# A change to a kernel

A Trainium2 kernel in raw Bass. Each change is traced through the code before it is run; then its result is given, and at the end why.

## The inputs

The reference program's inputs, by name, type and shape:

~~~text
dense_ctx: float32 [1024, 16]
ids: int32 [1024, 39]
tbl_0: float32 [12500, 16]
tbl_1: float32 [12500, 16]
tbl_2: float32 [125000, 16]
tbl_3: float32 [12500, 16]
tbl_4: float32 [1000, 16]
tbl_5: float32 [1250, 16]
tbl_6: float32 [1250, 16]
tbl_7: float32 [12500, 16]
tbl_8: float32 [1250, 16]
tbl_9: float32 [12500, 16]
tbl_10: float32 [125000, 16]
tbl_11: float32 [125000, 16]
tbl_12: float32 [12500, 16]
tbl_13: float32 [1000, 16]
tbl_14: float32 [125000, 16]
tbl_15: float32 [125000, 16]
tbl_16: float32 [125000, 16]
tbl_17: float32 [1000, 16]
tbl_18: float32 [125000, 16]
tbl_19: float32 [1250, 16]
tbl_20: float32 [1250, 16]
tbl_21: float32 [12500, 16]
tbl_22: float32 [1000, 16]
tbl_23: float32 [1000, 16]
tbl_24: float32 [1000, 16]
tbl_25: float32 [1000, 16]
tbl_26: float32 [12500, 16]
tbl_27: float32 [125000, 16]
tbl_28: float32 [1250, 16]
tbl_29: float32 [125000, 16]
tbl_30: float32 [1000, 16]
tbl_31: float32 [1250, 16]
tbl_32: float32 [1000, 16]
tbl_33: float32 [12500, 16]
tbl_34: float32 [12500, 16]
tbl_35: float32 [12500, 16]
tbl_36: float32 [1250, 16]
tbl_37: float32 [1250, 16]
tbl_38: float32 [125000, 16]
W_top1: float32 [400, 512]
b_top1: float32 [512]
W_top2: float32 [512, 256]
b_top2: float32 [256]
W_top3: float32 [256, 1]
L0_rec_f0: float32 [1521, 128]
L0_rec_f1: float32 [4992, 128]
L0_rec_f2: float32 [4992, 128]
~~~

## The kernel

This version passes the check below.

~~~python
import concourse.bass as bass
from concourse import mybir
from contextlib import ExitStack
FP32 = mybir.dt.float32
F32R = mybir.dt.float32r
I32 = mybir.dt.int32
ALU = mybir.AluOpType
ACT = mybir.ActivationFunctionType
AX = mybir.AxisListType
B, F, D, H = 1024, 39, 16, 128
N1, N2, ND = 512, 256, 16
P = 128
BLK_B = P // D
TILE_B = 4 * BLK_B
QUADS = B // P
TILES, BLOCKS = 4, 16
COLS = 4 * P
REP = 3
FX = F + 1
KPART = REP * F
SHIFTS = F // 2 + 1
PAIRK = (SHIFTS + REP - 1) // REP
LAST_ROWS = (SHIFTS - REP * (PAIRK - 1)) * F
X_AT = 320
X_LOADS, WIDE_STORES, DIAG_LOADS = 1, 2, BLK_B
PIECES = 10
A_PIECES = [0, 2, 4, 6, 8]
D_PIECES = [1, 3, 5, 7, 9]
D_OPS = sum(min(4, F - 4 * q) for q in D_PIECES)
PARTS = 4 * len(A_PIECES)
WARM_UP = 14
TREE = 3
BANKS = 4
S_PAIR = [3 + 4 * k for k in range(PAIRK)]
S_HIGH = [x + 1 for x in S_PAIR]
S_LOW = [x + 2 for x in S_PAIR]
S_SUM = [x + 7 for x in S_PAIR]
S_XBANK = 1
S_X = 17
G_LAG = 3
G_STEP = {10 * n + 32: (0, n) for n in range(4, BLOCKS - G_LAG)}
G_STEP.update({49: (0, 0), 53: (0, 1), 60: (0, 2), 64: (0, 3), 2: (1, 13), 12: (1, 14), 22: (1, 15)})
L3_STEP = 4
S_L3 = range(39, 39 + (F + L3_STEP - 1) // L3_STEP)
S_L3_COPY = 49
S_H1 = range(79, 79 + N1 // P)
S_RELU1 = range(83, 85)
S_H2 = range(86, 86 + N2 // P)
S_RELU2 = 88
S_Y = 119
Q_HALVE, Q_FINISH = 7, 8
CURS = 3
FIELDS = 4
GATHERS = (F + FIELDS - 1) // FIELDS
WIDE = F + 20
def rows_of(k):
    return KPART if k < PAIRK - 1 else LAST_ROWS
def g_made(u, at):
    late = [s for s, (back, _) in G_STEP.items() if s < at and (back == 0 or u > 0)]
    return max(0, u * BLOCKS - G_LAG) + len(late)
def x_turned(u, at):
    return min(QUADS * TILES, u * TILES + 1 + len([i for i in range(TILES) if 4 * PIECES * i + S_X <= at]))
def cin_kernel(nc, t, out):
    ctx = ExitStack()
    with ctx:
        def sb(name, shape, dt=FP32):
            return ctx.enter_context(nc.sbuf_tensor(name, shape, dt))
        def bank(name):
            return ctx.enter_context(nc.psum_tensor(name, [P, 512], FP32))
        def sem(name):
            return ctx.enter_context(nc.semaphore(name))
        ident = sb("ident", [P, P])
        w0_hi = sb("w0_hi", [KPART, PAIRK, H], F32R)
        w0_lo = sb("w0_lo", [KPART, PAIRK, H], F32R)
        w1_hi = sb("w1_hi", [P, F * H], F32R)
        w1_lo = sb("w1_lo", [P, F * H], F32R)
        w2 = sb("w2", [P, F, H])
        wt1 = sb("wt1", [P, 4, N1])
        wt2 = sb("wt2", [P, N1 // P, N2])
        wt3 = sb("wt3", [P, N2 // P])
        bt1 = sb("bt1", [P, N1 // P])
        bt2 = sb("bt2", [P, N2 // P])
        dense = sb("dense", [P, B])
        ids = sb("ids", [P, B // TILE_B, GATHERS], I32)
        first_row = sb("first_row", [P, GATHERS], I32)
        rows = [sb(f"rows{i}", [P, GATHERS], I32) for i in range(2)]
        emb = [sb(f"emb{i}", [P, GATHERS, D]) for i in range(2)]
        x_cols = [sb(f"x_cols{i}", [P, 4, FX]) for i in range(TILES)]
        x_rep = [sb(f"x_rep{i}", [KPART, COLS]) for i in range(2)]
        partners = [sb(f"partners{i}", [KPART, PAIRK, COLS]) for i in range(2)]
        pairs_hi = [sb(f"pairs_hi{i}", [KPART, COLS], F32R) for i in range(2)]
        pairs_lo = [sb(f"pairs_lo{i}", [KPART, COLS], F32R) for i in range(2)]
        cur1_hi = [sb(f"cur1_hi{i}", [P, COLS], F32R) for i in range(2)]
        cur1_lo = [sb(f"cur1_lo{i}", [P, COLS], F32R) for i in range(2)]
        parts = [sb(f"parts{i}", [P, PARTS, H]) for i in range(2)]
        tails = [sb(f"tails{i}", [P, 4, H]) for i in range(2)]
        cur2 = [sb(f"cur2_{i}", [P, H]) for i in range(CURS)]
        x_diag = [sb(f"x_diag{i}", [P, 4, BLK_B, FX]) for i in range(2)]
        G = sb("G", [P, TILES, FX, TILE_B])
        sum1 = sb("sum1", [P, B])
        h1 = sb("h1", [P, N1 // P, P])
        h2 = sb("h2", [P, N2 // P, P])
        sum2, sum3 = h2[:, 0, :], h2[:, 1, :]
        y = sum1[0:1, :]
        pieces = [bank(f"pieces{i}") for i in range(BANKS)]
        x_bank = bank("x_bank")
        pairs = bank("pairs")
        cur1_bank = bank("cur1_bank")
        gx_bank = bank("gx_bank")
        x_turns = [gx_bank[:, X_AT + j * F:X_AT + (j + 1) * F] for j in range(4)]
        h_sums = [cur1_bank[:, m * P:(m + 1) * P] for m in range(N1 // P)]
        h1_last = [pieces[m][:, 0:P] for m in range(N1 // P)]
        h2_last = [pairs[:, m * P:(m + 1) * P] for m in range(N2 // P)]
        w0_raw = partners[1][:, 0:2, :].rearrange("p j c -> p (j c)")[:, 0:PAIRK * H].rearrange(
            "p (k m) -> p k m", m=H)
        w0_swapped = partners[1][:, 2:4, :].rearrange("p j c -> p (j c)")[:, 0:PAIRK * H].rearrange(
            "p (k m) -> p k m", m=H)
        w1_raw = [(parts[i][:, 0:n, :], slice(i * PARTS * H, (i * PARTS + n) * H))
                  for i, n in ((0, PARTS), (1, F - PARTS))]
        shift_rows = G[0:KPART].rearrange("p t f b -> p (t f b)")[:, 0:PAIRK * KPART].rearrange(
            "p (k r) -> p k r", r=KPART)
        first_banks = pieces + [x_bank, pairs, gx_bank]
        first_pairs = partners[0]
        x_wide = t["x_wide"]
        const_loaded = sem("const_loaded")
        w0_loaded = sem("w0_loaded")
        w1_loaded = [sem(f"w1_loaded{i}") for i in range(2)]
        top_loaded = sem("top_loaded")
        ids_loaded = sem("ids_loaded")
        first_row_loaded = sem("first_row_loaded")
        zeros_set = sem("zeros_set")
        w0_summed = sem("w0_summed")
        w0_hi_ready = sem("w0_hi_ready")
        w0_lo_ready = sem("w0_lo_ready")
        w1_hi_ready = sem("w1_hi_ready")
        w1_lo_ready = sem("w1_lo_ready")
        gathered = [sem(f"gathered{i}") for i in range(2)]
        rows_ready = sem("rows_ready")
        ones_set = sem("ones_set")
        x_rep_loaded = [sem(f"x_rep_loaded{i}") for i in range(2)]
        transposed = sem("transposed")
        x_cols_ready = sem("x_cols_ready")
        x_bank_ready = sem("x_bank_ready")
        first_partners = sem("first_partners")
        rows_stored = sem("rows_stored")
        wide_stored = sem("wide_stored")
        partners_loaded = [sem(f"partners_loaded{i}") for i in range(2)]
        pairs_ready = sem("pairs_ready")
        pairs_hi_ready = sem("pairs_hi_ready")
        pairs_lo_ready = sem("pairs_lo_ready")
        pairs_used = sem("pairs_used")
        cur1_hi_ready = sem("cur1_hi_ready")
        cur1_lo_ready = sem("cur1_lo_ready")
        sum1_ready = sem("sum1_ready")
        l2d_ready = sem("l2d_ready")
        l2a_ready = sem("l2a_ready")
        acc_done = sem("acc_done")
        prod_done = sem("prod_done")
        tree_done = sem("tree_done")
        halved = sem("halved")
        cur2_ready = sem("cur2_ready")
        diag_cleared = sem("diag_cleared")
        x_diag_loaded = [sem(f"x_diag_loaded{i}") for i in range(2)]
        g_ready = sem("g_ready")
        g_copied = sem("g_copied")
        l3_ready = sem("l3_ready")
        l3_copied = sem("l3_copied")
        h1_ready = sem("h1_ready")
        h1_copied = sem("h1_copied")
        h2_ready = sem("h2_ready")
        h2_copied = sem("h2_copied")
        y_ready = sem("y_ready")
        y_copied = sem("y_copied")
        out_stored = sem("out_stored")
        block = ctx.enter_context(nc.Block())
        def wait(eng, s, value):
            if not isinstance(value, int) or value > 0:
                eng.wait_ge(s, value)
        def value(eng, v):
            if not isinstance(v, int):
                eng.compute_val(v)
            return v
        def over_quads(eng, quad):
            for u in range(QUADS):
                quad(u, u == 0, u == QUADS - 1)
        @block.sync
        def _(sp):
            sp.dma_start(ids[:], t["ids"]).then_inc(ids_loaded, 16)
            sp.dma_start(first_row[:], t["first_row"]).then_inc(first_row_loaded, 16)
            sp.dma_start(ident[:], t["ident"]).then_inc(const_loaded, 16)
            whole = KPART * (PAIRK - 1)
            sp.dma_start(w0_raw[:, 0:PAIRK - 1, :],
                         t["w0"][0:whole, :].rearrange("(k p) m -> p k m", p=KPART)).then_inc(w0_loaded, 16)
            sp.dma_start(w0_raw[0:LAST_ROWS, PAIRK - 1, :], t["w0"][whole:, :]).then_inc(w0_loaded, 16)
            sp.dma_start(w0_swapped[F:KPART, 0, :], t["w0_swapped"][0:KPART - F, :]).then_inc(w0_loaded, 16)
            sp.dma_start(w0_swapped[:, 1:PAIRK - 1, :], t["w0_swapped"][KPART - F:whole - F, :].rearrange(
                "(k p) m -> p k m", p=KPART)).then_inc(w0_loaded, 16)
            sp.dma_start(w0_swapped[0:LAST_ROWS, PAIRK - 1, :], t["w0_swapped"][whole - F:, :]
                         ).then_inc(w0_loaded, 16)
            for (part, cols), loaded in zip(w1_raw, w1_loaded):
                sp.dma_start(part, t["w1"][cols, :].rearrange("(f g) m -> g f m", g=H)).then_inc(loaded, 16)
            sp.dma_start(shift_rows, t["shift_rows"]).then_inc(const_loaded, 16)
            def store_tile(tile, i):
                gathers = value(sp, (tile - i % 2) * GATHERS * 8 + GATHERS * 16)
                flat = x_wide[bass.ds(tile, 1), :, :]
                src = emb[i % 2]
                sp.wait_ge(gathered[i % 2], gathers)
                whole = bass.AP(flat.tensor, flat.offset, [[D, P], [FIELDS * COLS, GATHERS], [1, D]])
                sp.dma_start(whole, src[:]).then_inc(rows_stored, 16)
                some = bass.AP(flat.tensor, flat.offset + (F + 1) * COLS, [[D, (FIELDS - 1) * TILE_B], [1, D]])
                sp.dma_start(some, src[TILE_B:P, 0, :]).then_inc(wide_stored, 16)
                more = bass.AP(flat.tensor, flat.offset + (F + FIELDS) * COLS, [[D, P], [FIELDS * COLS, 4], [1, D]])
                sp.dma_start(more, src[:, 1:5, :]).then_inc(wide_stored, 16)
            def load_x(tile, i):
                wait(sp, pairs_ready, (tile - 1) * PAIRK)
                wait(sp, x_cols_ready, tile - 1)
                sp.wait_ge(rows_stored, (tile + 1) * 16)
                first = x_wide[bass.ds(tile, 1), 0:F, :].rearrange("o r c -> (o r) c")
                for r in range(REP):
                    sp.dma_start(x_rep[i % 2][r * F:(r + 1) * F, :], first).then_inc(x_rep_loaded[i % 2], 16)
                sp.wait_ge(wide_stored, (tile + 1) * WIDE_STORES * 16)
            def load_partners(tile, i):
                if tile == 2:
                    sp.wait_ge(pairs_lo_ready, PAIRK)
                for r in range(REP):
                    steps = len(range(r, SHIFTS, REP))
                    first = x_wide[bass.ds(tile, 1), r:r + F, :].rearrange("o r c -> (o r) c")
                    src = bass.AP(first.tensor, first.offset, [[COLS, F], [REP * COLS, steps], [1, COLS]])
                    sp.dma_start(partners[i % 2][r * F:(r + 1) * F, 0:steps, :], src
                                 ).then_inc(partners_loaded[i % 2], 16)
            def load_diag(tile, i):
                turned, used = value(sp, tile + 1), value(sp, (tile - 1) * 4)
                sp.wait_ge(x_cols_ready, turned)
                wait(sp, g_ready, used)
                for b in range(BLK_B):
                    at = slice(b * D, (b + 1) * D)
                    sp.dma_start(x_diag[i % 2][at, :, b, :], x_cols[i][at]).then_inc(x_diag_loaded[i % 2], 16)
            store_tile(0, 0)
            load_x(0, 0)
            store_tile(1, 1)
            load_x(1, 1)
            sp.wait_ge(w0_lo_ready, 1)
            load_partners(1, 1)
            sp.wait_ge(diag_cleared, 2)
            load_diag(0, 0)
            def quad(u, first, last):
                for i in range(TILES):
                    tile, ahead = u * TILES + i, not (last and i >= TILES - 2)
                    if ahead:
                        store_tile(tile + 2, (i + 2) % TILES)
                        load_x(tile + 2, (i + 2) % TILES)
                        load_partners(tile + 2, (i + 2) % TILES)
                    if not (last and i == TILES - 1):
                        load_diag(tile + 1, (i + 1) % TILES)
                    if first and i == 0:
                        load_top()
            def load_top():
                sp.dma_start(w2[:], t["w2"].rearrange("(f g) m -> g f m", g=H)).then_inc(top_loaded, 16)
                sp.dma_start(wt1[:], t["wt1"].rearrange("(k p) n -> p k n", p=P)).then_inc(top_loaded, 16)
                sp.dma_start(wt2[:], t["wt2"].rearrange("(k p) n -> p k n", p=P)).then_inc(top_loaded, 16)
                sp.dma_start(wt3[:], t["wt3"]).then_inc(top_loaded, 16)
                sp.dma_start(bt1[:], t["bt1"]).then_inc(top_loaded, 16)
                sp.dma_start(bt2[:], t["bt2"]).then_inc(top_loaded, 16)
                sp.dma_start(dense[:], t["dense"]).then_inc(top_loaded, 16)
            over_quads(sp, quad)
            sp.wait_ge(y_copied, QUADS)
            sp.dma_start(out, y).then_inc(out_stored, 16)
            sp.wait_ge(out_stored, 16)
        @block.gpsimd
        def _(pool):
            def find_rows(tile, i):
                wait(pool, gathered[i % 2], value(pool, (tile - i % 2) * GATHERS * 8))
                wait(pool, rows_stored, (tile - 1) * 16)
                wait(pool, wide_stored, (tile - 1) * WIDE_STORES * 16)
                pool.tensor_tensor(rows[i % 2][:], ids[:, bass.ds(tile, 1), :].rearrange("p o j -> p (o j)"),
                                   first_row[:], ALU.add).then_inc(rows_ready, 1)
                pool.wait_ge(rows_ready, value(pool, tile + 1))
            def gather(tile, i, j):
                pool.indirect_dma_start(
                    emb[i % 2][:, j, :], None, t["table"],
                    bass.IndirectOffsetOnAxis(ap=rows[i % 2][:, j:j + 1], axis=0)).then_inc(gathered[i % 2], 16)
            def add_parts(u, n):
                g, v, out4 = u * BLOCKS + n, parts[n % 2], tails[n % 2]
                pool.wait_ge(prod_done, (g + 1) * len(A_PIECES))
                pool.wait_ge(acc_done, (g + 1) * D_OPS)
                pool.tensor_tensor(v[:, 0:8], v[:, 0:8], v[:, 8:16], ALU.add).then_inc(tree_done, 1)
                pool.wait_ge(tree_done, g * TREE + 1)
                pool.tensor_tensor(v[:, 0:4], v[:, 0:4], v[:, 4:8], ALU.add).then_inc(tree_done, 1)
                wait(pool, cur2_ready, g - 1)
                pool.wait_ge(tree_done, g * TREE + 2)
                pool.tensor_tensor(out4[:], v[:, 0:4], v[:, 16:20], ALU.add).then_inc(tree_done, 1)
            for i in range(TILES):
                pool.memset(x_cols[i][:, :, F:FX], 1.0).then_inc(ones_set, 1)
            pool.wait_ge(ids_loaded, 16)
            pool.wait_ge(first_row_loaded, 16)
            for tile in range(2):
                find_rows(tile, tile)
                for j in range(GATHERS):
                    gather(tile, tile, j)
            for i in range(2):
                pool.memset(x_diag[i][:], 0.0).then_inc(diag_cleared, 1)
            find_rows(2, 2)
            for j in range(GATHERS):
                gather(2, 2, j)
            find_rows(3, 3)
            def quad(u, first, last):
                for n in range(BLOCKS):
                    i, k = n // 4, n % 4
                    tile = u * TILES + i + 3
                    if not (last and i >= 1):
                        for j in range(GATHERS * k // 4, GATHERS * (k + 1) // 4):
                            gather(tile, i + 3, j)
                    if k == 3 and not last:
                        find_rows(tile + 1, i + 4)
                    if not (last and n == BLOCKS - 1):
                        add_parts(u, n)
            over_quads(pool, quad)
        @block.scalar
        def _(act):
            def weigh_piece(u, n, q):
                g, i = u * BLOCKS + n, A_PIECES.index(q)
                k = g * len(A_PIECES) + i
                if i == 0:
                    wait(act, tree_done, (g - 1) * TREE)
                    act.wait_ge(x_cols_ready, u * TILES + n // 4 + 1)
                act.wait_ge(l2a_ready, k + 1)
                src = pieces[(n * PIECES + q) % BANKS]
                for r in range(4):
                    f = 4 * q + r
                    last = nc.scalar.activation(parts[n % 2][:, 4 * i + r, :], src[:, r * H:(r + 1) * H], ACT.Copy,
                                                scale=x_cols[n // 4][:, n % 4, f:f + 1])
                last.then_inc(prod_done, 1)
            def copy_x_cols(tile, i):
                act.wait_ge(transposed, tile + 1)
                wait(act, acc_done, (tile - 3) * 4 * D_OPS)
                if i >= 2:
                    wait(act, x_diag_loaded[i % 2], (tile - i) // 2 * 16 * DIAG_LOADS)
                else:
                    wait(act, x_diag_loaded[i % 2], (tile - i - 2) // 2 * 16 * DIAG_LOADS)
                src = gx_bank[:, X_AT:X_AT + 4 * F].rearrange("p (j f) -> p j f", f=F)
                nc.scalar.activation(x_cols[i][:, :, 0:F], src, ACT.Copy).then_inc(x_cols_ready, 1)
            def copy_x_rep(tile, i):
                act.wait_ge(x_rep_loaded[i % 2], (tile - i % 2) * 8 * REP + 16 * REP)
                act.wait_ge(pairs_ready, tile * PAIRK)
                nc.scalar.activation(x_bank[0:KPART, :], x_rep[i % 2][:], ACT.Copy).then_inc(x_bank_ready, 1)
            def take_pairs_high(tile, i, k):
                g, buf, rows = tile * PAIRK + k, (i * PAIRK + k) % 2, rows_of(k)
                act.wait_ge(pairs_ready, g + 1)
                wait(act, pairs_used, g - 1)
                src = first_pairs[0:rows, k, :] if tile == 0 else pairs[0:rows, :]
                nc.scalar.activation(pairs_hi[buf][0:rows, :], src, ACT.Copy).then_inc(pairs_hi_ready, 1)
            def copy_cur1_hi(tile, i):
                act.wait_ge(pairs_used, (tile + 1) * PAIRK)
                wait(act, l2d_ready, (tile - 1) * 4 * len(D_PIECES))
                nc.scalar.activation(cur1_hi[i % 2][:], cur1_bank[:], ACT.Copy).then_inc(cur1_hi_ready, 1)
            def copy_g(u, n):
                g = u * BLOCKS + n
                act.wait_ge(g_ready, g + 1)
                if n == 0:
                    wait(act, l3_copied, u)
                dst = G[:, n // 4, :, (n % 4) * BLK_B:(n % 4 + 1) * BLK_B]
                nc.scalar.activation(dst, gx_bank[:, 0:FX * BLK_B].rearrange("p (b f) -> p f b", f=FX),
                                     ACT.Copy).then_inc(g_copied, 1)
            def copy_l3(u):
                act.wait_ge(l3_ready, u + 1)
                wait(act, y_ready, u)
                nc.scalar.activation(sum2.rearrange("p (t b) -> p t b", b=TILE_B), G[:, :, F, :], ACT.Copy)
                nc.scalar.activation(sum3, cur1_bank[:, 0:P], ACT.Copy).then_inc(l3_copied, 1)
            def relu1(u, half, sums=h_sums):
                act.wait_ge(top_loaded, 7 * 16)
                act.wait_ge(h1_ready, u + 1)
                wait(act, h2_ready, u)
                for m in range(half * N1 // P // 2, (half + 1) * N1 // P // 2):
                    last = nc.scalar.activation(h1[:, m, :], sums[m], ACT.Relu,
                                                bias=bt1[:, m:m + 1])
                last.then_inc(h1_copied, 1)
            def relu2(u, sums=h_sums):
                act.wait_ge(h2_ready, u + 1)
                act.wait_ge(h1_ready, u + 1)
                for m in range(N2 // P):
                    last = nc.scalar.activation(h2[:, m, :], sums[m], ACT.Relu,
                                                bias=bt2[:, m:m + 1])
                last.then_inc(h2_copied, 1)
            def copy_y(u):
                act.wait_ge(y_ready, u + 1)
                nc.scalar.activation(sum1[0:1, bass.ds(u * P, P)], cur1_bank[0:1, 0:P], ACT.Copy).then_inc(y_copied, 1)
            act.wait_ge(w0_summed, 1)
            nc.scalar.activation(w0_hi[:, 0:PAIRK - 1, :], w0_raw[:, 0:PAIRK - 1, :], ACT.Copy)
            nc.scalar.activation(w0_hi[0:LAST_ROWS, PAIRK - 1, :], w0_raw[0:LAST_ROWS, PAIRK - 1, :], ACT.Copy
                                 ).then_inc(w0_hi_ready, 1)
            for (part, cols), loaded in zip(w1_raw, w1_loaded):
                act.wait_ge(loaded, 16)
                nc.scalar.activation(w1_hi[:, cols], part.rearrange("p f m -> p (f m)"), ACT.Copy
                                     ).then_inc(w1_hi_ready, 1)
            act.wait_ge(ones_set, TILES)
            copy_x_cols(0, 0)
            for k in range(PAIRK):
                take_pairs_high(0, 0, k)
            copy_cur1_hi(0, 0)
            act.wait_ge(w1_lo_ready, 2)
            def quad(u, first, last):
                for i in range(TILES):
                    tile, more = u * TILES + i, not (last and i == TILES - 1)
                    for s in range(4 * PIECES):
                        n, q = 4 * i + s // PIECES, s % PIECES
                        if q in A_PIECES:
                            weigh_piece(u, n, q)
                        at = 4 * PIECES * i + s
                        if more and s == S_XBANK:
                            copy_x_rep(tile + 1, i + 1)
                        if more and s in S_HIGH:
                            take_pairs_high(tile + 1, i + 1, S_HIGH.index(s))
                        if more and s == S_X + 1:
                            copy_x_cols(tile + 1, (i + 1) % TILES)
                        if at - 1 in G_STEP:
                            back, b = G_STEP[at - 1]
                            if u >= back:
                                copy_g(u - back, b)
                        if not first:
                            if at == S_L3_COPY:
                                copy_l3(u - 1)
                            if at in S_RELU1:
                                relu1(u - 1, S_RELU1.index(at))
                            if at == S_RELU2:
                                relu2(u - 1)
                            if at - 1 == S_Y:
                                copy_y(u - 1)
                        if more and s == S_SUM[-1] + 1:
                            copy_cur1_hi(tile + 1, i + 1)
            over_quads(act, quad)
            u = QUADS - 1
            for n in range(BLOCKS - G_LAG, BLOCKS):
                copy_g(u, n)
            copy_l3(u)
            relu1(u, 0, h1_last)
            relu1(u, 1, h1_last)
            relu2(u, h2_last)
            copy_y(u)
        @block.vector
        def _(dve):
            def sum_piece(u, n, q):
                g, i = u * BLOCKS + n, D_PIECES.index(q)
                if i == 0:
                    dve.wait_ge(prod_done, g * len(A_PIECES) + 1)
                dve.wait_ge(l2d_ready, g * len(D_PIECES) + i + 1)
                src = pieces[(n * PIECES + q) % BANKS]
                for r in range(min(4, F - 4 * q)):
                    f, e = 4 * q + r, 4 * i + r
                    acc = parts[n % 2][:, r, :]
                    if i > 0 and r % 2 == 0:
                        dve.wait_ge(acc_done, g * D_OPS + min(e - 2, D_OPS))
                    nc.vector.scalar_tensor_tensor(acc, src[:, r * H:(r + 1) * H], x_cols[n // 4][:, n % 4, f:f + 1],
                                                   acc, ALU.mult, ALU.add).then_inc(acc_done, 1)
            def make_pairs(tile, i, k):
                g, rows = tile * PAIRK + k, rows_of(k)
                if k == 0:
                    dve.wait_ge(x_bank_ready, tile)
                    dve.wait_ge(partners_loaded[i % 2], (tile - i % 2) * 8 * REP + i % 2 * 16 * REP)
                dve.wait_ge(pairs_lo_ready, g)
                nc.vector.tensor_tensor(pairs[0:rows, :], partners[i % 2][0:rows, k, :], x_bank[0:rows, :],
                                        ALU.mult).then_inc(pairs_ready, 1)
            def make_first_pairs(k):
                rows = rows_of(k)
                dve.wait_ge(x_rep_loaded[0], 16 * REP)
                dve.wait_ge(first_partners, k + 1)
                nc.vector.tensor_tensor(first_pairs[0:rows, k, :], first_banks[k][0:rows, :], x_rep[0][0:rows, :],
                                        ALU.mult).then_inc(pairs_ready, 1)
            def take_pairs_low(tile, i, k):
                g, buf, rows = tile * PAIRK + k, (i * PAIRK + k) % 2, rows_of(k)
                dve.wait_ge(pairs_hi_ready, g + 1)
                wait(dve, pairs_used, g - 1)
                src = first_pairs[0:rows, k, :] if tile == 0 else pairs[0:rows, :]
                nc.vector.tensor_tensor(pairs_lo[buf][0:rows, :], src,
                                        pairs_hi[buf][0:rows, :].bitcast(FP32), ALU.subtract
                                        ).then_inc(pairs_lo_ready, 1)
            def take_cur1(tile, col, i):
                dve.wait_ge(cur1_hi_ready, tile + 1)
                nc.vector.tensor_tensor(cur1_lo[i % 2][:], cur1_bank[:], cur1_hi[i % 2][:].bitcast(FP32),
                                        ALU.subtract).then_inc(cur1_lo_ready, 1)
                nc.vector.tensor_reduce(sum1[:, bass.ds(col, TILE_B)],
                                        cur1_bank[:].rearrange("p (b d) -> p b d", d=D), AX.X, ALU.add
                                        ).then_inc(sum1_ready, 1)
            def add_last_parts():
                g, v, out4 = QUADS * BLOCKS - 1, parts[(BLOCKS - 1) % 2], tails[(BLOCKS - 1) % 2]
                dve.wait_ge(prod_done, (g + 1) * len(A_PIECES))
                dve.wait_ge(acc_done, (g + 1) * D_OPS)
                nc.vector.tensor_tensor(v[:, 0:8], v[:, 0:8], v[:, 8:16], ALU.add).then_inc(tree_done, 1)
                dve.wait_ge(tree_done, g * TREE + 1)
                nc.vector.tensor_tensor(v[:, 0:4], v[:, 0:4], v[:, 4:8], ALU.add).then_inc(tree_done, 1)
                dve.wait_ge(cur2_ready, g - 1)
                dve.wait_ge(tree_done, g * TREE + 2)
                nc.vector.tensor_tensor(out4[:], v[:, 0:4], v[:, 16:20], ALU.add).then_inc(tree_done, 1)
            def halve_tails(u, n):
                g, v = u * BLOCKS + n, tails[n % 2]
                dve.wait_ge(tree_done, (g + 1) * TREE)
                nc.vector.tensor_tensor(v[:, 0:2], v[:, 0:2], v[:, 2:4], ALU.add).then_inc(halved, 1)
            def finish_cur2(u, n):
                g, v = u * BLOCKS + n, tails[n % 2]
                wait(dve, g_ready, g - CURS + 1)
                dve.wait_ge(halved, g + 1)
                nc.vector.tensor_tensor(cur2[g % CURS][:], v[:, 0], v[:, 1], ALU.add).then_inc(cur2_ready, 1)
            nc.vector.memset(w0_swapped[0:F, 0, :], 0.0).then_inc(zeros_set, 1)
            dve.wait_ge(w0_loaded, 5 * 16)
            dve.wait_ge(zeros_set, 1)
            for rows, ks in ((KPART, slice(0, PAIRK - 1)), (LAST_ROWS, slice(PAIRK - 1, PAIRK))):
                last = nc.vector.tensor_tensor(w0_raw[0:rows, ks, :], w0_raw[0:rows, ks, :], w0_swapped[0:rows, ks, :],
                                               ALU.add)
            last.then_inc(w0_summed, 1)
            dve.wait_ge(w0_hi_ready, 1)
            for rows, ks in ((KPART, slice(0, PAIRK - 1)), (LAST_ROWS, slice(PAIRK - 1, PAIRK))):
                last = nc.vector.tensor_tensor(w0_lo[0:rows, ks, :], w0_raw[0:rows, ks, :],
                                               w0_hi[0:rows, ks, :].bitcast(FP32), ALU.subtract)
            last.then_inc(w0_lo_ready, 1)
            for n, (part, cols) in enumerate(w1_raw):
                dve.wait_ge(w1_hi_ready, n + 1)
                nc.vector.tensor_tensor(w1_lo[:, cols], part.rearrange("p f m -> p (f m)"),
                                        w1_hi[:, cols].bitcast(FP32), ALU.subtract).then_inc(w1_lo_ready, 1)
            make_first_pairs(0)
            for k in range(1, PAIRK):
                make_first_pairs(k)
                take_pairs_low(0, 0, k - 1)
            take_pairs_low(0, 0, PAIRK - 1)
            take_cur1(0, 0, 0)
            def quad(u, first, last):
                for i in range(TILES):
                    tile, more = u * TILES + i, not (last and i == TILES - 1)
                    for s in range(4 * PIECES):
                        n, q = 4 * i + s // PIECES, s % PIECES
                        if q in D_PIECES:
                            sum_piece(u, n, q)
                        if q in (Q_HALVE, Q_FINISH):
                            step = halve_tails if q == Q_HALVE else finish_cur2
                            if n >= 2:
                                step(u, n - 2)
                            elif not first:
                                step(u - 1, BLOCKS + n - 2)
                        if more and s in S_PAIR:
                            make_pairs(tile + 1, i + 1, S_PAIR.index(s))
                        if more and s in S_LOW:
                            take_pairs_low(tile + 1, i + 1, S_LOW.index(s))
                        if more and s == S_SUM[-1] + 2:
                            take_cur1(tile + 1, (tile + 1) * TILE_B, i + 1)
            over_quads(dve, quad)
            halve_tails(QUADS - 1, BLOCKS - 2)
            finish_cur2(QUADS - 1, BLOCKS - 2)
            add_last_parts()
            halve_tails(QUADS - 1, BLOCKS - 1)
            finish_cur2(QUADS - 1, BLOCKS - 1)
        @block.tensor
        def _(pe):
            def transpose_x(tile, i, gs):
                pe.wait_ge(x_rep_loaded[i % 2], (tile - i % 2) * 8 * REP + 16 * REP)
                wait(pe, x_cols_ready, tile)
                wait(pe, g_copied, gs)
                for j in range(4):
                    last = nc.tensor.transpose(x_turns[j], x_rep[i % 2][0:F, j * P:(j + 1) * P], ident[0:F, 0:F])
                last.then_inc(transposed, 1)
            def shift_first(k):
                if k == 0:
                    pe.wait_ge(x_rep_loaded[0], 16 * REP)
                if first_banks[k] is gx_bank:
                    pe.wait_ge(x_cols_ready, 1)
                nc.tensor.matmul(first_banks[k][0:rows_of(k), :], shift_rows[:, k, 0:rows_of(k)],
                                 x_rep[0][:], start=True, stop=True).then_inc(first_partners, 1)
            def sum_pairs(tile, i, k):
                g, buf, rows = tile * PAIRK + k, (i * PAIRK + k) % 2, rows_of(k)
                pe.wait_ge(pairs_lo_ready, g + 1)
                if k == 0:
                    wait(pe, cur1_lo_ready, tile)
                    wait(pe, sum1_ready, tile)
                    if i == 2:
                        wait(pe, l3_copied, tile // TILES)
                    if i == 3:
                        wait(pe, h2_copied, tile // TILES)
                    if i == TILES:
                        wait(pe, y_copied, tile // TILES - 1)
                hi, lo = pairs_hi[buf][0:rows, :], pairs_lo[buf][0:rows, :]
                nc.tensor.matmul(cur1_bank[:], w0_hi[0:rows, k, :], hi, start=k == 0, stop=False)
                nc.tensor.matmul(cur1_bank[:], w0_lo[0:rows, k, :], hi, start=False, stop=False)
                nc.tensor.matmul(cur1_bank[:], w0_hi[0:rows, k, :], lo, start=False, stop=k == PAIRK - 1
                                 ).then_inc(pairs_used, 1)
            def layer2_piece(u, n, q):
                width = min(4, F - 4 * q) * H
                dst = pieces[(n * PIECES + q) % BANKS]
                g, back = (u * BLOCKS + n, q - BANKS) if q >= BANKS else (u * BLOCKS + n - 1, q - BANKS + PIECES)
                if back in D_PIECES:
                    wait(pe, acc_done, g * D_OPS + min(4 * (D_PIECES.index(back) + 1), D_OPS))
                else:
                    wait(pe, prod_done, g * len(A_PIECES) + A_PIECES.index(back) + 1)
                lo, hi = cur1_lo[n // 4 % 2], cur1_hi[n // 4 % 2]
                cols = slice(n % 4 * P, (n % 4 + 1) * P)
                ws = slice(4 * q * H, 4 * q * H + width)
                nc.tensor.matmul(dst[:, 0:width], hi[:, cols], w1_hi[:, ws], start=True, stop=False)
                nc.tensor.matmul(dst[:, 0:width], hi[:, cols], w1_lo[:, ws], start=False, stop=False)
                nc.tensor.matmul(dst[:, 0:width], lo[:, cols], w1_hi[:, ws], start=False, stop=True
                                 ).then_inc(l2d_ready if q in D_PIECES else l2a_ready, 1)
            def make_g(u, n, turned=QUADS * TILES):
                g = u * BLOCKS + n
                pe.wait_ge(cur2_ready, g + 1)
                pe.wait_ge(x_cols_ready, turned)
                if n % 4 == 0:
                    tile = u * TILES + n // 4
                    pe.wait_ge(x_diag_loaded[n // 4 % 2], (tile - n // 4 % 2) * 8 * DIAG_LOADS + 16 * DIAG_LOADS)
                wait(pe, g_copied, g)
                nc.tensor.matmul(gx_bank[:, 0:FX * BLK_B], cur2[g % CURS][:],
                                 x_diag[n // 4 % 2][:, n % 4].rearrange("p b f -> p (b f)"),
                                 start=True, stop=True).then_inc(g_ready, 1)
            def layer3(u, step, tiles):
                if step == 0:
                    pe.wait_ge(top_loaded, 7 * 16)
                    pe.wait_ge(g_copied, (u + 1) * BLOCKS)
                    pe.wait_ge(cur1_lo_ready, tiles)
                    pe.wait_ge(sum1_ready, tiles)
                for f in range(step * L3_STEP, min(F, (step + 1) * L3_STEP)):
                    last = nc.tensor.matmul(cur1_bank[:, 0:P], w2[:, f, :], G[:, :, f, :], start=f == 0, stop=f == F - 1)
                if step == len(S_L3) - 1:
                    last.then_inc(l3_ready, 1)
            def top1_early(u, m, sums, tiles=QUADS * TILES):
                dst, ms = sums[m], slice(m * P, (m + 1) * P)
                if m == 0:
                    pe.wait_ge(cur1_lo_ready, tiles)
                    pe.wait_ge(sum1_ready, tiles)
                nc.tensor.matmul(dst, wt1[:, 0, ms], sum1[:, bass.ds(u * P, P)], start=True, stop=False)
                nc.tensor.matmul(dst, wt1[:, 3, ms], dense[:, bass.ds(u * P, P)], start=False, stop=False)
            def top1_late(u, m, sums):
                dst, ms = sums[m], slice(m * P, (m + 1) * P)
                nc.tensor.matmul(dst, wt1[:, 1, ms], sum2, start=False, stop=False)
                last = nc.tensor.matmul(dst, wt1[:, 2, ms], sum3, start=False, stop=True)
                if m == N1 // P - 1:
                    last.then_inc(h1_ready, 1)
            def top2(u, m, sums=h_sums):
                pe.wait_ge(h1_copied, (u + 1) * 2)
                for k in range(N1 // P):
                    last = nc.tensor.matmul(sums[m], wt2[:, k, m * P:(m + 1) * P], h1[:, k, :],
                                            start=k == 0, stop=k == N1 // P - 1)
                if m == N2 // P - 1:
                    last.then_inc(h2_ready, 1)
            def top3(u, tiles=QUADS * TILES):
                pe.wait_ge(h2_copied, u + 1)
                pe.wait_ge(cur1_lo_ready, tiles)
                pe.wait_ge(sum1_ready, tiles)
                for k in range(N2 // P):
                    last = nc.tensor.matmul(cur1_bank[0:1, 0:P], wt3[:, k:k + 1], h2[:, k, :], start=k == 0,
                                            stop=k == N2 // P - 1)
                last.then_inc(y_ready, 1)
            def warm_up(count, bank):
                for _ in range(count):
                    nc.tensor.matmul(bank[:], w1_hi[:, 0:P], w1_hi[:, 0:512], start=True, stop=True)
            pe.wait_ge(w1_hi_ready, 1)
            pe.wait_ge(gathered[0], GATHERS * 16)
            warm_up(WARM_UP, pieces[0])
            pe.wait_ge(const_loaded, 2 * 16)
            for k in range(PAIRK):
                shift_first(k)
                if k == 1:
                    transpose_x(0, 0, 0)
            pe.wait_ge(w0_hi_ready, 1)
            pe.wait_ge(w0_lo_ready, 1)
            for k in range(PAIRK):
                sum_pairs(0, 0, k)
            pe.wait_ge(w1_hi_ready, 2)
            pe.wait_ge(w1_lo_ready, 2)
            warm_up(6, pieces[3])
            def quad(u, first, last):
                for i in range(TILES):
                    tile, more = u * TILES + i, not (last and i == TILES - 1)
                    pe.wait_ge(cur1_hi_ready, tile + 1)
                    pe.wait_ge(cur1_lo_ready, tile + 1)
                    for s in range(4 * PIECES):
                        n, q = 4 * i + s // PIECES, s % PIECES
                        at = 4 * PIECES * i + s
                        layer2_piece(u, n, q)
                        if more and s == S_X:
                            transpose_x(tile + 1, (i + 1) % TILES, g_made(u, at))
                        if more and s in S_SUM:
                            sum_pairs(tile + 1, i + 1, S_SUM.index(s))
                        if at in G_STEP:
                            back, b = G_STEP[at]
                            if u >= back:
                                make_g(u - back, b, x_turned(u, at))
                        if not first:
                            if at in S_L3:
                                layer3(u - 1, S_L3.index(at), u * TILES + 2)
                            if at in S_H1:
                                if at == S_H1[0]:
                                    pe.wait_ge(l3_copied, u)
                                top1_early(u - 1, S_H1.index(at), h_sums, u * TILES + 3)
                                top1_late(u - 1, S_H1.index(at), h_sums)
                            if at in S_H2:
                                top2(u - 1, S_H2.index(at))
                            if at == S_Y:
                                top3(u - 1, u * TILES + 4)
            over_quads(pe, quad)
            u = QUADS - 1
            pe.wait_ge(cur1_lo_ready, QUADS * TILES)
            pe.wait_ge(sum1_ready, QUADS * TILES)
            warm_up(4, cur1_bank)
            make_g(u, BLOCKS - 3)
            warm_up(4, cur1_bank)
            make_g(u, BLOCKS - 2)
            pe.wait_ge(acc_done, QUADS * BLOCKS * D_OPS)
            pe.wait_ge(prod_done, QUADS * BLOCKS * len(A_PIECES))
            for m in range(N1 // P):
                top1_early(u, m, h1_last)
            warm_up(5, cur1_bank)
            make_g(u, BLOCKS - 1)
            for step in range(len(S_L3)):
                layer3(u, step, QUADS * TILES)
            pe.wait_ge(l3_copied, u + 1)
            for m in range(N1 // P):
                top1_late(u, m, h1_last)
            for m in range(N2 // P):
                top2(u, m, h2_last)
            top3(u)
def kernel(**inputs):
    import numpy as np
    import concourse.bacc as bacc
    from concourse.bass_utils import run_bass_kernel_spmd
    i = np.arange(F)
    w0 = np.asarray(inputs["L0_rec_f0"])
    rows = np.concatenate([i * F + (i + s) % F for s in range(SHIFTS)])
    swapped = np.concatenate([(i + s) % F * F + i for s in range(1, SHIFTS)])
    field = np.minimum(np.arange(GATHERS * FIELDS), F) % F
    tables = [np.asarray(inputs[f"tbl_{f}"]) for f in range(F)]
    begins = np.concatenate([[0], np.cumsum([len(v) for v in tables])[:-1]]).astype(np.int32)
    by_field = np.asarray(inputs["ids"]).reshape(B // TILE_B, TILE_B, F)[:, :, field]
    ids = by_field.reshape(B // TILE_B, TILE_B, GATHERS, FIELDS).transpose(3, 1, 0, 2).reshape(P, B // TILE_B, GATHERS)
    first_row = np.repeat(begins[field].reshape(GATHERS, FIELDS).T, TILE_B, axis=0)
    wt1 = np.zeros((4 * P, N1), np.float32)
    wt1[0:3 * P + ND] = np.asarray(inputs["W_top1"])
    dense = np.zeros((P, B), np.float32)
    dense[0:ND] = np.asarray(inputs["dense_ctx"]).T
    k, row = np.arange(PAIRK)[:, None], np.arange(KPART)[None, :]
    source = (row % F + REP * k + row // F) % F
    shift_rows = np.zeros((KPART, PAIRK, KPART), np.float32)
    shift_rows[0:F] = np.arange(F)[:, None, None] == source
    def by_partition(v):
        return np.ascontiguousarray(np.asarray(v).reshape(-1, P).T)
    arrays = {
        "ids": np.ascontiguousarray(ids), "first_row": np.ascontiguousarray(first_row),
        "w0": w0[rows], "w0_swapped": w0[swapped],
        "w1": np.asarray(inputs["L0_rec_f1"]), "w2": np.asarray(inputs["L0_rec_f2"]),
        "wt1": wt1, "bt1": by_partition(inputs["b_top1"]),
        "wt2": np.asarray(inputs["W_top2"]), "bt2": by_partition(inputs["b_top2"]),
        "wt3": by_partition(inputs["W_top3"]),
        "dense": dense,
        "ident": np.eye(P, dtype=np.float32),
        "shift_rows": shift_rows, "table": np.concatenate(tables, axis=0),
    }
    nc = bacc.Bacc("TRN2", target_bir_lowering=False, num_devices=1)
    t = {k: nc.dram_tensor(f"in_{k}", v.shape, mybir.dt.from_np(v.dtype), kind="ExternalInput").ap()
         for k, v in arrays.items()}
    t["x_wide"] = nc.dram_tensor("x_wide", (B // TILE_B, WIDE, COLS), FP32, kind="Internal").ap()
    out = nc.dram_tensor("out", (1, B), FP32, kind="ExternalOutput").ap()
    cin_kernel(nc, t, out)
    r = run_bass_kernel_spmd(nc, [{f"in_{k}": v for k, v in arrays.items()}], core_ids=[0])
    return r.results[0]["out"].reshape(B, 1)
~~~

## The check

Each version is built for the chip and then run in the instruction-level simulator with its race detector on. The run must end, and the outputs must be finite and agree with the reference within bounds. A version can fail by a data race, a semaphore race, a deadlock, NaN or inf, wrong values, a read of memory that it has not written, or a refusal by the build. The simulator fills memory that was never written with NaN and refuses most reads of bytes that still belong to an earlier tile. The race detector takes semaphore waits and drains, with what follows from them, as order. Queue order serves between TensorE's matmuls and transposes, except in the row-tile case below; on another engine it does not order a compute instruction's write after an earlier compute instruction's read, whatever the distance. It also counts as data races, when nothing orders them, two engines on one PSUM bank and 32-partition quadrant, reads included; two matmuls from different row tiles of one tiling mode into one bank and quadrant; and two Pool instructions in which different Q7 cores both read or both write the same 16 partitions, the cores being counted from each operand's start partition. A wait on an engine's compute instruction covers its earlier compute instructions. Most reads of SBUF or PSUM bytes last written under another tensor's name are refused, padding included.

## Change 1, to the kernel above

~~~diff
--- before.py
+++ after.py
@@ -45,9 +45,9 @@
 S_L3_COPY = 49
 S_H1 = range(79, 79 + N1 // P)
 S_RELU1 = range(83, 85)
-S_H2 = range(86, 86 + N2 // P)
-S_RELU2 = 88
-S_Y = 119
+S_H2 = range(119, 119 + N2 // P)
+S_RELU2 = 122
+S_Y = 158
 Q_HALVE, Q_FINISH = 7, 8
 CURS = 3
 FIELDS = 4
@@ -568,12 +568,14 @@
                 if k == 0:
                     wait(pe, cur1_lo_ready, tile)
                     wait(pe, sum1_ready, tile)
+                    if i == 1:
+                        wait(pe, y_copied, tile // TILES - 1)
                     if i == 2:
                         wait(pe, l3_copied, tile // TILES)
                     if i == 3:
-                        wait(pe, h2_copied, tile // TILES)
+                        wait(pe, h1_copied, tile // TILES * 2)
                     if i == TILES:
-                        wait(pe, y_copied, tile // TILES - 1)
+                        wait(pe, h2_copied, tile // TILES - 1)
                 hi, lo = pairs_hi[buf][0:rows, :], pairs_lo[buf][0:rows, :]
                 nc.tensor.matmul(cur1_bank[:], w0_hi[0:rows, k, :], hi, start=k == 0, stop=False)
                 nc.tensor.matmul(cur1_bank[:], w0_lo[0:rows, k, :], hi, start=False, stop=False)
@@ -628,8 +630,10 @@
                 last = nc.tensor.matmul(dst, wt1[:, 2, ms], sum3, start=False, stop=True)
                 if m == N1 // P - 1:
                     last.then_inc(h1_ready, 1)
-            def top2(u, m, sums=h_sums):
+            def top2(u, m, sums=h_sums, tiles=QUADS * TILES):
                 pe.wait_ge(h1_copied, (u + 1) * 2)
+                pe.wait_ge(cur1_lo_ready, tiles)
+                pe.wait_ge(sum1_ready, tiles)
                 for k in range(N1 // P):
                     last = nc.tensor.matmul(sums[m], wt2[:, k, m * P:(m + 1) * P], h1[:, k, :],
                                             start=k == 0, stop=k == N1 // P - 1)
@@ -687,9 +691,9 @@
                                 top1_early(u - 1, S_H1.index(at), h_sums, u * TILES + 3)
                                 top1_late(u - 1, S_H1.index(at), h_sums)
                             if at in S_H2:
-                                top2(u - 1, S_H2.index(at))
+                                top2(u - 1, S_H2.index(at), h_sums, u * TILES + 4)
                             if at == S_Y:
-                                top3(u - 1, u * TILES + 4)
+                                top3(u - 1, min(u * TILES + 5, QUADS * TILES))
             over_quads(pe, quad)
             u = QUADS - 1
             pe.wait_ge(cur1_lo_ready, QUADS * TILES)
~~~

### Trace

1. Hunks in order.
   - Constants: `S_H2` moves from steps 86–87 to 119–120, `S_RELU2` from 88 to 122, and `S_Y` from 119 to 158. `copy_y` runs at `at - 1 == S_Y`, so it moves from 120 to 159.
   - `sum_pairs`: the waits before the first matmul into `cur1_bank` become `y_copied` for `i == 1`, `h1_copied` for `i == 3`, and `h2_copied` for `i == TILES`.
   - `top2`: gains a `tiles` argument and waits on `cur1_lo_ready` and `sum1_ready`.
   - Call sites: `top2` gets `u * TILES + 4`; `top3` gets `min(u * TILES + 5, QUADS * TILES)`.
   - The bank concerned is `cur1_bank`. No shape, buffer or semaphore is added.

2. Occupancy of `cur1_bank` within a quad. `PAIRK` is 7, so `S_PAIR` is 3, 7, …, 27 and `S_SUM` is 10, 14, …, 34. The hi copy is at s = 35 and `take_cur1` at s = 36. Layer 1 therefore holds the bank at steps 10–36, 50–76, 90–116 and 130–156. Layer 3 uses 39–49 and h1 uses 79–84, both unchanged. The new h2 use at 119–122 falls in the gap after 116. The new y use at 158–159 falls after 156, and 159 is the last step, so `copy_y` is still reached within the 160 steps.

3. Is each layer 1 start ordered after the last reader of the bank? The calls are `sum_pairs(tile + 1, i + 1, ...)`.
   - `i == 1`, tile 4u+1: `wait(pe, y_copied, tile // TILES - 1)` is u-1. For u = 0 and 1 it is skipped, and no y has been made yet. For u = 2 it asks 1, which `copy_y(0)` at step 159 of quad 1 supplies. For u = 7 it asks 6, supplied by `copy_y(5)` in quad 6.
   - `i == 2`: `l3_copied` of u, from step 49. Unchanged.
   - `i == 3`: `h1_copied` of 2u. `relu1(u - 1, ...)` runs twice at 83 and 84 and brings the count to 2u before step 90.
   - `i == TILES`, tile 4u+4: tile // 4 - 1 is u, and `relu2(u - 1)` at 122 gives `h2_copied` u before step 130.
   These four close without a cycle, because each supplier comes earlier in the schedule than its wait.

4. `top2` and DVE reads. In quad u, `top2(..., u * TILES + 4)` waits until tile 4u+3 has been reduced. That take is at step 116 of the same quad, so the counts can be met. For u = 7 the value is 32, and tile 31 is the last, made at i = 2. The ACT read of h1 is covered by `pe.wait_ge(h1_copied, (u + 1) * 2)`. The tail call takes the default 32, already met.

5. `top3` at 158. For u = 1 it asks 9, meaning tile 8, taken at step 156 of that quad. For u = 7, min(33, 32) is 32. The relu2 reads of `cur1_bank` are ordered by `pe.wait_ge(h2_copied, u + 1)`. Both counts are reachable.

6. Do the aliased SBUF tiles survive the later times? `sum2` and `sum3` are slices of `h2`. `copy_l3(u-1)` in quad u at step 49 waits `y_ready` of u-1, which `top3(u-2)` reached at step 158 of quad u-1. `relu2` waits `h1_ready` before it overwrites sum2 and sum3. `relu1` waits for the previous `h2_ready` before it rewrites h1. All are one-way waits on earlier work. `copy_y` writes sum1 row 0 at (u-1)*P, after `top1_early(u-1)` read it at steps 79–82.

7. Who writes `cur1_bank` after the last in-loop y? In quad 7, `more` is false at i = 3, so no `sum_pairs` runs at 130–154. The PE order from step 158 is: `layer2_piece(7, 15, 8)`, `top3(6, 32)`, `layer2_piece(7, 15, 9)`. Then the tail follows:
   `pe.wait_ge(cur1_lo_ready, QUADS * TILES)`, `pe.wait_ge(sum1_ready, QUADS * TILES)`, `warm_up(4, cur1_bank)`.
   The warm-up matmuls write `bank[:]`, all 128 partitions by 512 columns. On ACT, `copy_y(6)` at step 159 reads `cur1_bank[0:1, 0:P]` once `y_ready` reaches 7. Is anything ordering the warm-up after that read?

8. Candidates for that order.
   - The two tail waits: value 32 was already required inside `top3`, and DVE reached it at the take for tile 31. They say nothing of ACT's step 159.
   - `layer2_piece(7, 15, 9)`: q = 9, back = 5, in `D_PIECES` at index 2, so it waits `acc_done` for piece 5 of block 15. DVE's sum of piece 5 waits on `prod_done` of g*5+1 (piece 0) and `l2d_ready`. Both precede `copy_y` in ACT's order.
   - `y_copied`: the PE waits for it only in `sum_pairs` at `i == 1`, and quad 7's such wait was for 6, at step 10. The value 7 from `copy_y(6)` is waited on by no PE instruction.
   - The next PE waits, in `make_g(u, BLOCKS - 3)`, come after the first warm-up.
   So no chain leads from `copy_y(6)` to the first warm-up matmul.

9. How was the old order closed? With `copy_y` at step 120, ACT went on to `weigh_piece` products for later blocks, and later `layer2_piece` calls waited on those `prod_done` counts, which cover earlier ACT instructions. At 159 no ACT product follows: the last, piece 8, comes at step 158 before `copy_y`. The incidental cover is gone.

10. Consequence. ACT's read starts on `y_ready` while PE needs only one more piece and then writes the same bytes with meaningless products. The Trainium skill's PSUM page says that a TensorE write and a ScalarE access in one bank and quadrant at once collide, and that the hardware does not arbitrate. Under the check, the unordered pair is a data race whatever the timing. A late ACT could also copy warm-up data into y columns 768–895, giving wrong values as a second effect.

11. Weighing. The six middle hand-overs all have a closing wait, no count is unreachable, and no operand form changes. The fault certain on every schedule is the unordered pair in the tail: `warm_up(4, cur1_bank)` against `copy_y(6)`. Wrong values depend on timing and rank below it. The forecast is a data race on `cur1_bank`.

Verdict before the run: it fails with a data race (chance of passing: 4 in 100).

### Result

The version failed with a data race.

~~~text
PsumBankConflict: PSUM bank conflict (core 0): Activation READ(cur1_bank) and the earlier PE WRITE(cur1_bank) both use PSUM bank 6, partitions 0-31, and nothing orders them: the earlier instruction is PE instruction #5251 and engine Activation is only synchronized with PE instructions through #5244.
Prior Instruction I-21527 :  PE Matmult out=[dt.float32@cur1_bank_set:[[512, 128], [1, 512]]] in=[dt.float32r@w1_hi_set:[[4992, 128], [1, 512]], dt.float32r@w1_hi_set:[[4992, 128], [1, 128]]] start_tensor_calc=True stop_tensor_calc=True tile_size=(128, 128) tile_position=(0, 0) 
Current Instruction I-7808 : ACT Activation wait:S[y_ready]>=7 out=[dt.float32@sum1_set+768:[[1024, 1], [1, 128]]] in=[dt.float32@cur1_bank_set:[[512, 1], [1, 128]], 0, 1, 0] func=ActivationFunctionType.Copy  update:S[y_copied]++1
~~~

## Why change 1 failed

Another version passed the same check. Against the failing version:

~~~diff
--- before.py
+++ after.py
@@ -698,16 +698,17 @@
             u = QUADS - 1
             pe.wait_ge(cur1_lo_ready, QUADS * TILES)
             pe.wait_ge(sum1_ready, QUADS * TILES)
-            warm_up(4, cur1_bank)
+            warm_up(4, x_bank)
             make_g(u, BLOCKS - 3)
-            warm_up(4, cur1_bank)
+            warm_up(4, x_bank)
             make_g(u, BLOCKS - 2)
             pe.wait_ge(acc_done, QUADS * BLOCKS * D_OPS)
             pe.wait_ge(prod_done, QUADS * BLOCKS * len(A_PIECES))
             for m in range(N1 // P):
                 top1_early(u, m, h1_last)
-            warm_up(5, cur1_bank)
+            warm_up(5, x_bank)
             make_g(u, BLOCKS - 1)
+            pe.wait_ge(y_copied, u)
             for step in range(len(S_L3)):
                 layer3(u, step, QUADS * TILES)
             pe.wait_ge(l3_copied, u + 1)
~~~

The rule comes from the check and the message: two engines on one PSUM bank and quadrant need an order. `S_Y = 158` puts `copy_y(6)` at step 159 of quad 7, the last ACT work in the loop. In the PE order, `top3(6, 32)` raises `y_ready` to 7, `layer2_piece(7, 15, 9)` follows, then the tail's `warm_up(4, cur1_bank)` writes all of `cur1_bank`. The tail's two waits ask for 32, which `top3` already required, and piece 9 waits on `acc_done` for piece 5. None covers `copy_y(6)`. The message names this pair: the matmul reads `w1_hi`, and the read goes to `sum1_set+768`, 6*128, under `y_ready>=7`. In the passing kernel `copy_y` ran at step 120, so later `prod_done` waits covered it.

Moving the first two warm-ups to `x_bank` cures the fault; its last readers precede the `cur1_lo_ready` 32 wait. The third was already ordered: `make_g(u, BLOCKS - 2)` waits `g_copied` 126, which follows `copy_y(6)` on ACT. By the code `pe.wait_ge(y_copied, u)` is redundant too, since `layer3` waits `g_copied` 128 (not run alone).

A chip is harmed: y can be copied from warm-up products, and the skill's PSUM page says colliding accesses raise an error and mostly return wrong data.

The trace in hindsight. The forecast was right. Steps 7 and 8 decided it: the tail's warm-up write against `copy_y(6)`, with 32 already met, piece 9 tied to piece 5, and 7 of `y_copied` awaited by no PE instruction. The message shows that pair, with `y_ready>=7` and offset 768, so columns 768–895 recount correctly. No step's conclusion is false, but step 8 is loose in one place: the `prod_done` wait stands before DVE's sum of piece 1, which runs ahead of piece 5, and `l2d_ready` is raised by the PE, so it has no place in ACT's order. Step 9's account of the lost cover also recounts: the last ACT product, piece 8, is at step 158. Steps 3 to 6 are consistent with the passing version, which keeps those lines. The wrong values of step 10 are a second effect of the same pair; the passing version does not have it. No step rested on left-out lines.

To carry over. When a loop step that reads a PSUM bank is moved to the end of the last trip, check the code after the loop for the bank's next writer, and look for a PE wait that covers that read rather than the incidental cover of later work.
